# A change to a kernel

A Trainium2 kernel in raw Bass. Each change is traced through the code before it is run; then its result is given, and at the end why.

## The inputs

From the reference program:

~~~python
kernel_name = 'mk_adj_ffn_d2_adj_r2_b4b8c9'
~~~

The reference program's inputs, by name, type and shape:

~~~text
x: float32 [4096, 256]
adj: float32 [4096, 4096]
L0_gnn_W: float32 [256, 256]
L0_gnn_b: float32 [256]
L0_ffn_Wg: float32 [256, 8]
L0_ffn_bg: float32 [8]
L0_ffn_W1: float32 [8, 256, 1024]
L0_ffn_b1: float32 [8, 1024]
L0_ffn_W2: float32 [8, 1024, 256]
L0_ffn_b2: float32 [8, 256]
L1_gnn_W: float32 [256, 256]
L1_gnn_b: float32 [256]
~~~

## The kernel

This version passes the check below. Parts that the changes do not touch are left out, as marked.

~~~python
import concourse.bass as bass
from concourse import mybir
P = 128
T = 4096
NT = T // P
D = 256
DC = D // P
F = 1024
FC = F // P
E = 8
G = 8
NG = NT // G
SWEEP = 1024
NS = T // SWEEP
OT = SWEEP // P
# ... lines 16 to 22 stand in the diff
SR = SLOT // P
MAX_SLOTS = (2 * T + E * (SLOT - 1)) // SLOT
MAX_PAIRS = (MAX_SLOTS + 1) // 2
BLOCKS = 2 * MAX_PAIRS * SR
WS = 64.0
YS = 256.0
EPS = 1e-5
F32 = mybir.dt.float32
F16 = mybir.dt.float16
# ... lines 32 to 35 left out
AX = mybir.AxisListType.X
ds = bass.ds
UNITS = 2 * E * DC
W2_UNIT0 = E * DC
# ... lines 40 to 46 left out
FLAG = 1.875
SUM_SCALE = 0.25
SUM2_SCALE = 1.0 / 512
W0C = D + 2 + E
class Steps:
    def __init__(self, eng, sem, base=0):
        self.eng, self.sem, self.base, self.n = eng, sem, base, 0
    def did(self, ins):
        ins.then_inc(self.sem, 1)
        self.n += 1
    def wait(self):
        self.eng.wait_ge(self.sem, self.base + self.n)
    def link(self, ins):
        self.did(ins)
        self.wait()
def program(nc, x, adjT, W0, b0, Wg, bg, W1, b1t, W2, b2, WL, bL, identity, upper, out):
    ln_rows = nc.dram_tensor("ln_rows", [T + P, ROW], F32, kind="Internal").ap()
    x_rows = nc.dram_tensor("x_rows", [T + P, D], F32, kind="Internal").ap()
    end = nc.sbuf_usable_end - 32
    bottom = -(-nc.sbuf_base // 64) * 64
    X_AT = (end - NT * D * 4) // 64 * 64
    W_AT = X_AT + NT * D * 4 - UNITS * 2 * 1024 * 2
    size = {F32: 4, F16: 2, I32: 4, I16: 2}
    class Region:
        def __init__(self, at, top):
            self.at, self.top = at, top
        def __call__(self, name, shape, dt):
            n = size[dt]
            for k in shape[1:]:
                n *= k
            t = nc.alloc_sbuf_tensor_at(name, shape, dt, offset=self.at)
            self.at += -(-n // 64) * 64
            assert self.at <= self.top, (name, self.at, self.top)
            return t
    keep = Region(bottom, W_AT)
    ident = keep("ident", [P, P], F32)
    ident16 = keep("ident16", [P, P], F16)
    before = keep("before", [P, P], F32)
# ... lines 85 to 87 left out
    zeros16 = keep("zeros16", [P, P], F16)
    bL_all = keep("bL_all", [P, D], F32)
    bg_all = keep("bg_all", [P, E], F32)
    w0s = keep("w0s", [P, 2, DC, W0C], F16)
    wLs = keep("wLs", [P, 2, DC, D], F16)
# ... lines 93 to 95 left out
    val_i = keep("val_i", [P, NT], I32)
    val = keep("val", [P, NT], F32)
# ... lines 98 to 105 left out
    stats = keep("stats", [P, G, 6], F32)
    mv = keep("mv", [P, G, 2], F32)
    carry = keep("carry", [P, 2], F32)
    ve = keep("ve", [P, G], F32)
    std = keep("std", [P, G], F32)
    rstd = keep("rstd", [P, G], F32)
    nt1 = keep("nt1", [P, G], F32)
    nt2 = keep("nt2", [P, G], F32)
    degp = keep("degp", [P, NS, NT], F32)
    rdeg = keep("rdeg", [P, NT], F32)
    dinv = keep("dinv", [P, NT], F32)
# ... lines 117 to 121 left out
    WORK_AT = keep.at
    x_sb = Region(X_AT, end)("x_sb", [P, NT, D], F32)
    experts = Region(W_AT, end)("experts", [P, UNITS, 2, 1024], F16)
    work = Region(WORK_AT, W_AT)
    agg = work("agg", [P, NT, D], F32)
    AFTER_AGG = work.at
    HALF_UNIT = 512
    w1_flat = experts[:, 0:W2_UNIT0, :, :].rearrange("p u h (k f) -> p (u h k) f", f=HALF_UNIT)
    def w1_part(half, h):
        return w1_flat[:, ds(half * 2 + h, 1), :].rearrange("p a f -> p (a f)")
# ... lines 132 to 137 stand in the diff
    def sem(name):
        if name not in sems:
            sems[name] = nc.alloc_semaphore(name)
        return sems[name]
    def tile_stats(v, st, b, row):
# ... lines 143 to 175 stand in the diff
            for left, right in ((hi, 0), (lo, 0), (hi, 1)):
                last = pe.matmul(dst, left[:, c, cols], w[:, right, c, 0:width], start=(k == 0), stop=(k == 3 * DC - 1))
                k += 1
        return last
    def flags_of(tile):
        return tile.bitcast(F16).rearrange("p (i two) -> p i two", two=2)[:, :, 1]
    w = Region(W_AT + W2_UNIT0 * 4096, X_AT)
    feat0 = w("feat0", [P, NT, 2, D], F16)
    w = Region(X_AT, end)
    adj_f = [w(f"adj_f{b}", [P, SWEEP], F32) for b in range(RING)]
    adj_0 = [flags_of(adj_f[b][:, :]) for b in range(RING)]
# ... lines 187 to 228 left out
    row = w("row", [P, 2, NT], F32)
# ... lines 230 to 256 left out
    adj_v = adjT.rearrange("(j p) i -> j p i", p=P)
    W1_unit = W1.rearrange("e (c p) f -> (e c) p f", p=P)
    mine = lambda s: pb[4 * (s % 2):4 * (s % 2) + 4]
    other = lambda s: pb[4 * ((s + 1) % 2):4 * ((s + 1) % 2) + 4]
# ... lines 261 to 264 left out
    for s, at in ((0, range(5, 30, 8)), (1, range(4, 30, 5)), (2, range(4, 30, 5))):
# ... lines 266 to 282 left out
    XT_FROM, ROWS_OUT_AT, ROWS_OUT_LAST = 14, 4, 20
    PIECES = ((0, 2), (2, 6), (8, 8), (16, 8), (24, 8))
    with nc.Block() as block:
        @block.sync
        def _(sp):
            def load_unit(u):
                sp.wait_ge(sem("unit_lo"), u + 1)
                sp.dma_start(unit_f[u % 2][:, :], W1_unit[u]).then_inc(sem(f"unit_loaded{u % 2}"), 16)
            for s in range(NS):
                for j in range(NT):
                    sp.wait_ge(sem("adj_used"), s * NT + j + 1)
                    sp.wait_ge(sem("deg_ready"), s * NT + j + 1)
                    sp.dma_start(adj_f[j % RING][:, :], adj_v[j, :, s * SWEEP:(s + 1) * SWEEP]).then_inc(sem(f"adj_full{j % RING}"), 16)
# ... lines 296 to 462 left out
            def low_sums(s):
                for k in range(4):
                    ib, c = k // DC, k % DC
                    v.wait_ge(sem("sum_hi_ready"), s * 4 + k + 1)
                    v.scalar_tensor_tensor(out=sum_lo[:, c, ib * HALF_SWEEP:(ib + 1) * HALF_SWEEP], in0=mine(s)[k][:, :],
                                           scalar=SUM_SCALE, in1=sum_hi[:, c, ib * HALF_SWEEP:(ib + 1) * HALF_SWEEP],
                                           op0=ALU.mult, op1=ALU.subtract).then_inc(sem("sum_lo_ready"), 1)
# ... lines 470 to 839 left out
        def _(pe):
            pe.sem_inc(sem("adj_used"), RING)
            def tile_sums(s, j):
                pe.wait_ge(sem(f"adj_full{j % RING}"), (s * (NT // RING) + j // RING) * 16 + 16)
                if s == 0:
                    pe.wait_ge(sem("hid_lo_ready"), j + 1 + 2)
                for h in range(2):
                    for c in range(DC):
                        for ib in range(IB):
                            last = pe.matmul(mine(s)[ib * DC + c][:, :], feat0[:, j, h, c * P:(c + 1) * P],
                                             adj_0[j % RING][:, ib * HALF_SWEEP:(ib + 1) * HALF_SWEEP],
                                             start=(j == 0 and h == 0), stop=(j == NT - 1 and h == 1))
                last.then_inc(sem("adj_used"), 1)
            def rows_out(n, bank):
                k = n % OT
                project(pe, bank[:, 0:W0C], sum_hi, sum_lo, slice(k * P, (k + 1) * P), w0s, W0C).then_inc(sem("agg_ps_ready"), 1)
            def transpose_row(n):
# ... lines 857 to 863 left out
                last.then_inc(sem("xT_ps_ready"), 1)
            def gate_row(n):
# ... lines 866 to 873 left out
                last.then_inc(sem("xT_used"), 1)
            def weight_work(j):
                if j == 10:
# ... lines 877 to 879 left out
                    last.then_inc(sem("wg_sum_ready"), 1)
                if j == 16:
                    pe.wait_ge(sem("b0_loaded"), 16)
                    pe.wait_ge(sem("wgc_ready"), 1)
                    for kc in range(DC):
                        for c in range(DC):
                            last = pe.transpose(pb[7][:, kc * D + c * P:kc * D + (c + 1) * P], w_f[:, 0, c, kc * P:(kc + 1) * P], ident[:, :])
                    last.then_inc(sem("w0T_ps_ready"), 1)
                if j == 28:
                    pe.wait_ge(sem("w0T_ready"), 1)
                    for c in range(DC):
                        for kc in range(DC):
                            last = pe.matmul(pb[7][:, c * E:(c + 1) * E], w0T[:, kc, c * P:(c + 1) * P], wgc[:, kc, :],
                                             start=(kc == 0), stop=(kc == DC - 1))
                    last.then_inc(sem("w0g_ps_ready"), 1)
# ... lines 895 to 909 left out
            for s in range(1, NS):
# ... lines 911 to 913 left out
                else:
                    pe.wait_ge(sem("agg_taken"), (s - 1) * OT + 4)
                at = ROWS_OUT_LAST if s == NS - 1 else ROWS_OUT_AT
# ... lines 917 to 929 left out
            pe.wait_ge(sem("x1_ready"), (NS - 1) * OT)
            for k in range(OT):
                pe.wait_ge(sem("sum_lo_ready"), (NS - 1) * 4 + k // 4 * DC + DC)
# ... lines 933 to 935 left out
            pe.wait_ge(sem("tail_taken"), OT)
# ... lines 937 to 941 left out
            pe.matmul(pb[1][:, 0:NT * E], ones16[:, :], chosen[1], start=False, stop=True).then_inc(sem("ranks_ready"), 1)
# ... lines 943 to 952 left out
    act_h = [w(f"act_h{i}", [P, 2, FC, SLOT], F16) for i in range(2)]
# ... lines 954 to 958 left out
    y_f = w("y_f", [P, SR, D], F32)
    b2_all = w("b2_all", [P, E, D], F32)
    UH = 1024 // D
    with nc.Block() as block:
        @block.sync
# ... lines 964 to 969 stand in the diff
            more = pool.value_load(table[0:1, MORE_PAIRS:MORE_PAIRS + 1], min_val=T // SLOT - 1, max_val=MAX_PAIRS - 1)
            def gather(i, indices, at):
                for r in range(SR):
                    pool.indirect_dma_start(rows[i][:, r, :], None, ln_rows[:, :],
                                            bass.IndirectOffsetOnAxis(ap=indices[:, at + r:at + r + 1], axis=0)
                                            ).then_inc(sem(f"rows_loaded{i}"), 16)
            def add_rows(i, r):
                pool.indirect_dma_start(x_rows[:, :], bass.IndirectOffsetOnAxis(ap=token[i][:, r:r + 1], axis=0),
                                        y[i][:, r, :], None, compute_op=ALU.add).then_inc(sem("landed"), 16)
            def landed_until(s, r):
                pool.wait_ge(sem("landed"), (s * SR + r) * 16 + 16)
                pool.sem_inc(sem("waited"), 1)
            def take_tokens(s, i):
                pool.tensor_copy(token[i][:, :], tokens[:, ds(s * SR, (AHEAD + 1) * SR)]).then_inc(sem("token_ready"), 1)
                pool.wait_ge(sem("token_ready"), s + 1 + 1)
            def scaled(s):
                pool.wait_ge(sem("y_scaled"), (s + 2) * SR)
                pool.sem_inc(sem("waited"), 1)
# ... lines 988 to 998 left out
            with pool.Fori(0, more) as pr:
                for k in range(2):
# ... lines 1001 to 1005 left out
                    pool.sem_inc(sem("waited"), 1)
# ... lines 1007 to 1012 left out
                    pool.sem_inc(sem("y_free"), 1)
# ... lines 1014 to 1024 left out
            pool.sem_inc(sem("slots_done"), 1)
        @block.tensor
        def _(pe):
            pe.sem_inc(sem("rT_ps_ready"), 1)
            pe.sem_inc(sem("y_ps_ready"), 2)
            more = pe.value_load(table[0:1, MORE_PAIRS:MORE_PAIRS + 1], min_val=T // SLOT - 1, max_val=MAX_PAIRS - 1)
            def transposes(i):
                dst = pb[i][:, :].bitcast(F16).rearrange("p (h c n) -> p h c n", h=2, c=DC)
                for h in range(2):
                    for c in range(DC):
                        for r in range(SR):
                            last = pe.transpose(dst[:, h, c, r * P:(r + 1) * P],
                                                rows[i][:, r, 0:D].bitcast(F16)[:, h * D + c * P:h * D + (c + 1) * P], ident16[:, :])
                last.then_inc(sem("rT_ps_ready"), 1)
            def expert_of(s):
                return pe.value_load(table[0:1, ds(s, 1)], min_val=0, max_val=E - 1)
            def first_layer(s, i):
                e = expert_of(s)
                pe.wait_ge(sem("rT_ready"), s + 1 + 1)
                for q in range(FQ):
# ... lines 1045 to 1054 left out
                    last.then_inc(sem("act_ps_ready"), 1)
# ... lines 1056 to 1059 left out
            def second_layer(s, i):
                e = expert_of(s)
                pe.wait_ge(sem("y_taken"), s + 1 + 1)
                pe.wait_ge(sem("w2_parts"), e * 2 + 2)
# ... lines 1064 to 1073 left out
                last.then_inc(sem("y_ps_ready"), 1)
# ... lines 1075 to 1089 left out
        def _(a):
            a.sem_inc(sem("act_f_ready"), FQ)
            a.activation(warm[:, :], std[:, :], ACT.Gelu)
            more = a.value_load(table[0:1, MORE_PAIRS:MORE_PAIRS + 1], min_val=T // SLOT - 1, max_val=MAX_PAIRS - 1)
            with a.Fori(0, more + 1) as pr:
                for i in range(2):
                    s = pr * 2 + i
                    e = a.value_load(table[0:1, ds(s, 1)], min_val=0, max_val=E - 1)
                    for q in range(FQ):
                        a.wait_ge(sem("act_ps_ready"), s * FQ + q + 1)
                        a.wait_ge(sem("act_h_ready"), s * FQ + q + 1)
                        for k in range(2):
                            last = a.activation(act_f[q][:, k, :], pb[2 + q][:, k * SLOT:(k + 1) * SLOT], ACT.Gelu,
                                                bias=b1_sb[:, ds(e * FC + (2 * q + k), 1)], scale=1.0 / WS)
                        last.then_inc(sem("act_f_ready"), 1)
        @block.vector
        def _(v):
            v.sem_inc(sem("rT_ready"), 1)
            v.sem_inc(sem("act_h_ready"), FQ)
            v.sem_inc(sem("y_taken"), 2)
            v.sem_inc(sem("y_scaled"), SR)
# ... lines 1111 to 1129 left out
            def split_late(k):
                v.wait_ge(sem("late_hi"), k + 1)
                v.scalar_tensor_tensor(out=experts[:, LATE_UNIT0 + k, 1, :], in0=late_stage[k][:, :], scalar=WS,
                                       in1=experts[:, LATE_UNIT0 + k, 0, :], op0=ALU.mult, op1=ALU.subtract
                                       ).then_inc(sem("w2_parts"), 1)
            def take_y(s, i):
# ... lines 1136 to 1139 left out
                for r in range(SR):
                    last = v.scalar_tensor_tensor(out=y_f[:, r, :], in0=pb[6 + r][:, 0:D], scalar=1.0 / WS,
                                                  in1=b2_all[:, ds(e, 1), :].rearrange("p a d -> p (a d)"),
                                                  op0=ALU.mult, op1=ALU.add)
                last.then_inc(sem("y_taken"), 1)
# ... lines 1145 to 1149 left out
            v.sem_inc(sem("w2_parts"), LATE_UNIT0 - W2_UNIT0)
# ... lines 1151 to 1156 left out
            with v.Fori(0, more) as pr:
                for k in range(2):
                    s = pr * 2 + (k + 1)
                    split_hidden(s, (k + 1) % 2)
                    next_rows(s + 1, k)
                    take_y(s - 1, k)
# ... lines 1163 to 1184 stand in the diff
    hot = w("hot", [P, G, 3 * 16], F32)
    top = w("top", [P, G, 3], F32)
    idx = w("idx", [P, G, 3], F32)
    idx_i = w("idx_i", [P, G, 3], I32)
    val = w("val", [P, G], F32)
    val_i = w("val_i", [P, G], I32)
    sh_i = w("sh_i", [P, 2, G], I32)
    sh_f = w("sh_f", [P, 2, G], F32)
    flag = w("flag", [P, G, 3], F32)
    act2 = w("act2", [P, 2, G], F32)
    res = w("res", [P, G], F32)
    res_i = w("res_i", [P, G], I32)
    nib_i = w("nib_i", [P, G, 2], I32)
# ... lines 1198 to 1252 stand in the diff
                v.tensor_scalar(root_in[:, :], cnt[:, :], 1e-30, None, ALU.max).then_inc(sem("cnt_ready"), 1)
                v.wait_ge(sem("cnt_root"), 1)
                st.link(v.reciprocal(dinv[:, :], root[:, :]))
                st.link(v.tensor_tensor(square[:, :], dinv[:, :], dinv[:, :], ALU.mult))
                st.link(v.tensor_tensor(root[:, :], square[:, :], root_in[:, :], ALU.mult))
                st.link(v.tensor_scalar(square[:, :], root[:, :], -0.5, 1.5, ALU.mult, ALU.add))
                st.link(v.tensor_tensor(root[:, :], square[:, :], dinv[:, :], ALU.mult))
                st.link(v.scalar_tensor_tensor(out=dinv[:, :], in0=cnt[:, :], scalar=0.0, in1=root[:, :],
# ... lines 1261 to 1454 stand in the diff
    from concourse.bass_utils import run_bass_kernel_spmd
    arrays = {
        "x": np.asarray(x),
        "adjT": np.asarray(adj).T,
        "W0": np.asarray(L0_gnn_W), "b0": np.asarray(L0_gnn_b),
        "Wg": np.asarray(L0_ffn_Wg), "bg": np.asarray(L0_ffn_bg),
# ... lines 1461 to 1463 left out
        "WL": np.asarray(L1_gnn_W).T, "bL": np.asarray(L1_gnn_b),
# ... lines 1465 to 1474 left out
~~~

## The check

Each version is built for the chip and then run in the instruction-level simulator with its race detector on. The run must end, and the outputs must be finite and agree with the reference within bounds. A version can fail by a data race, a semaphore race, a deadlock, NaN or inf, wrong values, a read of memory that it has not written, or a refusal by the build. The simulator fills memory that was never written with NaN and refuses most reads of bytes that still belong to an earlier tile. The race detector takes semaphore waits and drains, with what follows from them, as order. Queue order serves between TensorE's matmuls and transposes, except in the row-tile case below; on another engine it does not order a compute instruction's write after an earlier compute instruction's read, whatever the distance. It also counts as data races, when nothing orders them, two engines on one PSUM bank and 32-partition quadrant, reads included; two matmuls from different row tiles of one tiling mode into one bank and quadrant; and two Pool instructions in which different Q7 cores both read or both write the same 16 partitions, the cores being counted from each operand's start partition. A wait on an engine's compute instruction covers its earlier compute instructions. Most reads of SBUF or PSUM bytes last written under another tensor's name are refused, padding included.

## Change 1, to the kernel above

~~~diff
--- before.py
+++ after.py
@@ -16,7 +16,7 @@
 RING = 8
 NJG = NT // RING
 RING2 = 16
-NJG2 = NT // RING2
+EARLY = 4
 HALF_SWEEP = 512
 IB = SWEEP // HALF_SWEEP
 SLOT = 256
@@ -132,6 +132,7 @@
     stage = [Region(X_AT + 16384 + k * 4096, end)(f"stage{k}", [P, 1024], F32) for k in range(MIDDLE_RING)]
     late_stage = [Region(W_AT - 16384 + k * 4096, W_AT)(f"late_stage{k}", [P, 1024], F32) for k in range(UNITS - LATE_UNIT0)]
     LATE_AT = W_AT - 16384
+    adj_early = [Region(LATE_AT + k * 4096, W_AT)(f"adj_early{k}", [P, SWEEP], F32) for k in range(EARLY)]
     W2_u = W2.rearrange("e (h f p) d -> (e h) p f d", p=P, f=FC // 2)
     pb = [nc.alloc_psum_tensor(f"bank{i}", [P, 512], F32) for i in range(8)]
     sems = {}
@@ -143,33 +144,9 @@
         st.wait()
         st.did(v.memset(carry[:, 0:1], 0.0))
         st.did(v.bn_stats(stats[:, b, :], row))
-    def norm_stats(v, st, tile, tag, turn):
-        if tile is not None:
-            st.did(v.memset(carry[:, 0:1], 0.0))
-            for b in range(G):
-                st.did(v.bn_stats(stats[:, b, :], tile(b)))
-        st.wait()
-        st.did(v.memset(carry[:, 1:2], 0.0))
-        for b in range(G):
-            st.did(v.bn_aggr(mv[:, b, :], stats[:, b, :]))
-        st.wait()
-        v.tensor_scalar(ve[:, :], mv[:, :, 1], EPS, None, ALU.add).then_inc(sem(tag + "var_ready"), 1)
-        v.wait_ge(sem(tag + "std_ready"), turn + 1)
-        st.link(v.reciprocal(rstd[:, :], std[:, :]))
-        st.link(v.tensor_tensor(nt1[:, :], rstd[:, :], rstd[:, :], ALU.mult))
-        st.link(v.tensor_tensor(nt2[:, :], nt1[:, :], ve[:, :], ALU.mult))
-        st.link(v.tensor_scalar(nt1[:, :], nt2[:, :], -0.5, 1.5, ALU.mult, ALU.add))
-        st.link(v.tensor_tensor(nt2[:, :], nt1[:, :], rstd[:, :], ALU.mult))
-        st.link(v.tensor_copy(rstd[:, :], nt2[:, :]))
-    NORM_STEPS = 2 * G + 8
-    NORM_STEPS_TILEWISE = NORM_STEPS - 1 + G
     def norm_root(a, tag, turn):
         a.wait_ge(sem(tag + "var_ready"), turn + 1)
         a.activation(std[:, :], ve[:, :], ACT.Sqrt).then_inc(sem(tag + "std_ready"), 1)
-    def transpose_tile(pe, src, dst):
-        for c in range(DC):
-            last = pe.transpose(dst[:, c * P:(c + 1) * P], src[:, c * P:(c + 1) * P], ident[:, :])
-        return last
     def project(pe, dst, hi, lo, cols, w, width):
         k = 0
         for c in range(DC):
@@ -964,6 +941,9 @@
         def _(sp):
             sp.dma_start(b2_all[:, :, :].rearrange("p e n -> p (e n)"), b2.rearrange("(a e) n -> a (e n)", a=1).partition_broadcast(P)
                          ).then_inc(sem("b2_loaded"), 16)
+            sp.wait_ge(sem("w2_parts"), UNITS - W2_UNIT0)
+            for j in range(EARLY):
+                sp.dma_start(adj_early[j][:, :], adj_v[j, :, 0:SWEEP]).then_inc(sem(f"adj_g_full{j}"), 16)
         @block.gpsimd
         def _(pool):
             pool.sem_inc(sem("y_free"), 2)
@@ -1163,22 +1143,27 @@
             split_hidden(more * 2 + 1, 1)
             take_y(more * 2, 0)
             take_y(more * 2 + 1, 1)
-    w = Region(WORK_AT, X_AT)
+    w = Region(WORK_AT, LATE_AT)
     feat = w("feat", [P, NT, 2, D], F16)
-    adj_g = [w(f"adj_g{b}", [P, SWEEP], F32) for b in range(RING2)]
-    adj_1 = [flags_of(adj_g[b][:, :]) for b in range(RING2)]
     agg_hi = w("agg_hi", [P, DC, SWEEP], F16)
     agg_lo = w("agg_lo", [P, DC, SWEEP], F16)
+    w = Region(W_AT, X_AT)
+    adj_g = adj_early + [w(f"adj_g{b}", [P, SWEEP], F32) for b in range(EARLY, RING2)]
+    adj_1 = [flags_of(adj_g[b][:, :]) for b in range(RING2)]
     scale = w("scale", [P, G], F32)
     scaled = w("scaled", [P, 2, D], F32)
-    eye = w("eye", [P, P], F16)
+    grow = w("grow", [P, P], F32)
     dinv_y = w("dinv_y", [P, NT], F32)
     cnt = w("cnt", [P, NT], F32)
     root_in = w("root_in", [P, NT], F32)
     root = w("root", [P, NT], F32)
     square = w("square", [P, NT], F32)
     proj = w("proj", [P, 2, D], F32)
-    z = w("z", [P, G, D], F32)
+    made = [w(f"made{i}", [P, G, D], F32) for i in range(2)]
+    factor = w("factor", [P, G], F32)
+    shift = w("shift", [P, G], F32)
+    LOOKED = 112
+    z = w("z", [P, G, LOOKED], F32)
     rank = w("rank", [P, 3 * 16], F32)
     step16_i = w("step16_i", [P, 16], I32)
     step16 = w("step16", [P, 16], F32)
@@ -1198,55 +1183,83 @@
     nib = w("nib", [P, G, 2], F32)
     add32 = w("add32", [P, G, 2, 16], F32)
     out_v = out.rearrange("(n p) d -> p n d", p=P)
+    x2_v = x_rows[0:T, :].rearrange("(n p) d -> p n d", p=P)
     MARK, OP_SHL, OP_SHR, ALU_LO, OUTPUT_LO = 0, 39, 40, 64, 128
-    assert OT == G and NJG2 == 2 and OT == 4 * NJG2
-    OUT_AT = (4, 7, 10, 13)
+    assert ALU_LO + 48 == LOOKED
+    GROUPS = ((0, 8), (8, 8), (16, 8), (24, 4), (28, 4))
+    LAST_GROUP = len(GROUPS) - 1
+    assert sum(tiles for _, tiles in GROUPS) == NT
+    ROWS_FROM = 3
+    last_banks = [pb[k] for k in (2, 3, 6, 7)]
+    def halves(s):
+        return GROUPS[s][1] * P // HALF_SWEEP
+    def sums_before(s):
+        return sum(halves(i) * DC for i in range(s))
+    def slot_of(s, j):
+        return (s * NT + j) % RING2
+    def loads_of(s, j):
+        return ((s * NT + j) // RING2 + 1) * 16
+    def own(s, j):
+        return GROUPS[s][0] <= j < GROUPS[s][0] + GROUPS[s][1]
+    def bank_of(s, k):
+        return last_banks[k] if s == LAST_GROUP else other(s + 1)[k % 4]
     with nc.Block() as block:
         @block.sync
         def _(sp):
-            for g in range(NG):
-                sp.dma_start(x_sb[:, g * G:(g + 1) * G, :], x_rows[g * G * P:(g + 1) * G * P, :].rearrange("(n p) d -> p n d", p=P)
-                             ).then_inc(sem(f"x2_loaded{g}"), 16)
-            for s in range(NS):
-                with sp.Fori(0, NJG2) as jg:
-                    for b in range(RING2):
-                        sp.wait_ge(sem("adj_g_used"), jg * RING2 + (s * NT + b + 1))
-                        sp.dma_start(adj_g[b][:, :], adj_v[ds(jg * RING2 + b, 1), :, s * SWEEP:(s + 1) * SWEEP]
-                                     .rearrange("a p i -> p (a i)")).then_inc(sem(f"adj_g_full{b}"), 16)
-            sp.wait_ge(sem("out_ready"), NG)
-            sp.wait_ge(sem("rest_added"), 2 * NG)
-            sp.dma_start(out_v[:, (NG - 1) * G:, :], x_sb[:, (NG - 1) * G:, :]).then_inc(sem("last_stored"), 16)
+            def load_x2(g):
+                at, tiles = PIECES[g]
+                sp.dma_start(x_sb[:, at:at + tiles, :], x2_v[:, at:at + tiles, :]).then_inc(sem(f"x_loaded{g}"), 16)
+            def load_tile(s, j):
+                at, tiles = GROUPS[s]
+                sp.wait_ge(sem("adj_g_used"), s * NT + j + 1)
+                sp.dma_start(adj_g[slot_of(s, j)][:, 0:tiles * P], adj_v[j, :, at * P:(at + tiles) * P]
+                             ).then_inc(sem(f"adj_g_full{slot_of(s, j)}"), 16)
+            load_x2(0)
+            for g in range(1, len(PIECES)):
+                load_x2(g)
+                if g < 4:
+                    for j in range(g * 4, g * 4 + 4):
+                        load_tile(0, j)
+            for s in range(len(GROUPS)):
+                for j in range(16 if s == 0 else 0, NT):
+                    load_tile(s, j)
+            at, tiles = GROUPS[LAST_GROUP]
+            sp.wait_ge(sem("out_ready"), LAST_GROUP + 1)
+            sp.dma_start(out_v[:, at:at + tiles, :], made[LAST_GROUP % 2][:, 0:tiles, :]).then_inc(sem("last_stored"), 16)
             sp.wait_ge(sem("last_stored"), 16)
         @block.gpsimd
         def _(pool):
             pool.iota(step16_i[:, :], [[1, 16]], base=0, channel_multiplier=0).then_inc(sem("step16_ready"), 1)
-            def add_rest(g):
-                pool.wait_ge(sem("z_ready"), g + 1)
-                for cols in (slice(0, OUTPUT_LO), slice(OUTPUT_LO + 32, D)):
-                    rest = x_sb[:, g * G:(g + 1) * G, cols]
-                    pool.tensor_tensor(rest, rest, z[:, :, cols], ALU.add).then_inc(sem("rest_added"), 1)
-            def store(g):
-                pool.wait_ge(sem("out_ready"), g + 1)
-                pool.wait_ge(sem("rest_added"), 2 * g + 2)
-                pool.dma_start(out_v[:, g * G:(g + 1) * G, :], x_sb[:, g * G:(g + 1) * G, :]).then_inc(sem("out_stored"), 16)
+            def add_self(s, t):
+                k = t - GROUPS[s][0]
+                square_block = adj_g[slot_of(s, t)][:, k * P:(k + 1) * P]
+                pool.wait_ge(sem(f"adj_g_full{slot_of(s, t)}"), loads_of(s, t))
+                pool.tensor_tensor(square_block, square_block, grow[:, :], ALU.mult).then_inc(sem("self_scaled"), 1)
+                pool.wait_ge(sem("self_scaled"), t + 1)
+                pool.tensor_tensor(square_block, square_block, ident[:, :], ALU.add).then_inc(sem("self_added"), 1)
+            def store(s):
+                at, tiles = GROUPS[s]
+                pool.wait_ge(sem("out_ready"), s + 1)
+                pool.dma_start(out_v[:, at:at + tiles, :], made[s % 2][:, 0:tiles, :]).then_inc(sem("out_stored"), 16)
             pool.sem_inc(sem("feat_ready"), 2)
-            with pool.Fori(0, NT // 2) as h:
-                for i in range(2):
-                    n = h * 2 + i
-                    pool.wait_ge(sem("feat_hi_ready"), n + 1)
-                    pool.sem_inc(sem("waited"), 1)
-                    pool.tensor_tensor(feat[:, ds(n, 1), 1, :].rearrange("p a d -> p (a d)"), scaled[:, i, :],
-                                       feat[:, ds(n, 1), 0, :].rearrange("p a d -> p (a d)"), ALU.subtract
-                                       ).then_inc(sem("feat_ready"), 1)
-            for g in range(NG - 1):
-                add_rest(g)
-                store(g)
-            add_rest(NG - 1)
-            pool.wait_ge(sem("out_stored"), 16 * (NG - 1))
+            pool.wait_ge(sem("grow_ready"), 1)
+            for n in range(NT):
+                if own(0, n):
+                    add_self(0, n)
+                pool.wait_ge(sem("feat_hi_ready"), n + 1)
+                pool.tensor_tensor(feat[:, n, 1, :], scaled[:, n % 2, :], feat[:, n, 0, :], ALU.subtract
+                                   ).then_inc(sem("feat_ready"), 1)
+            for s in range(1, len(GROUPS)):
+                at, tiles = GROUPS[s]
+                for t in range(at, at + tiles):
+                    add_self(s, t)
+                store(s - 1)
+            pool.wait_ge(sem("out_stored"), 16 * LAST_GROUP)
         @block.vector
         def _(v):
             v.sem_inc(sem("proj_ready"), 4)
             v.sem_inc(sem("x3_ready"), 2)
+            v.tensor_scalar(grow[:, :], ident[:, :], 254.0, 1.0, ALU.mult, ALU.add).then_inc(sem("grow_ready"), 1)
             def count_roots():
                 st = Steps(v, sem("v_root"))
                 st.link(v.tensor_scalar(cnt[:, :], tail[:, :, 0], 1.0 / (FLAG * SUM_SCALE), 1.0, ALU.mult, ALU.add))
@@ -1261,194 +1274,181 @@
                                                op0=ALU.is_gt, op1=ALU.mult))
             count_roots()
             st = Steps(v, sem("v_const2"))
-            v.tensor_scalar(eye[:, :], ident[:, :], FLAG, None, ALU.mult).then_inc(sem("eye_ready"), 1)
             st.did(v.tensor_scalar(dinv_y[:, :], dinv[:, :], 1.0 / (YS * FLAG * SUM2_SCALE * WS), None, ALU.mult))
             v.wait_ge(sem("step16_ready"), 1)
             st.link(v.tensor_copy(step16[:, :], step16_i[:, :]))
             for k in range(3):
                 st.did(v.tensor_scalar(rank[:, k * 16:(k + 1) * 16], step16[:, :], -1.0, 16.0, ALU.mult, ALU.add))
             st.wait()
+            def factors(st, tiles, tag, turn):
+                part = slice(0, tiles)
+                st.wait()
+                st.did(v.memset(carry[:, 1:2], 0.0))
+                for b in range(tiles):
+                    st.did(v.bn_aggr(mv[:, b, :], stats[:, b, :]))
+                st.wait()
+                v.tensor_scalar(ve[:, part], mv[:, part, 1], EPS, None, ALU.add).then_inc(sem(tag + "var_ready"), 1)
+                v.wait_ge(sem(tag + "std_ready"), turn + 1)
+                st.link(v.reciprocal(rstd[:, part], std[:, part]))
+                st.link(v.tensor_tensor(nt1[:, part], rstd[:, part], rstd[:, part], ALU.mult))
+                st.link(v.tensor_tensor(nt2[:, part], nt1[:, part], ve[:, part], ALU.mult))
+                st.link(v.tensor_scalar(nt1[:, part], nt2[:, part], -0.5, 1.5, ALU.mult, ALU.add))
+                st.link(v.tensor_tensor(rstd[:, part], nt1[:, part], rstd[:, part], ALU.mult))
             def low_sums(s):
-                for k in range(4):
+                for k in range(halves(s) * DC):
                     ib, c = k // DC, k % DC
-                    v.wait_ge(sem("agg_hi_ready"), s * 4 + k + 1)
+                    v.wait_ge(sem("agg_hi_ready"), sums_before(s) + k + 1)
                     v.scalar_tensor_tensor(out=agg_lo[:, c, ib * HALF_SWEEP:(ib + 1) * HALF_SWEEP], in0=mine(s)[k][:, :],
                                            scalar=SUM2_SCALE, in1=agg_hi[:, c, ib * HALF_SWEEP:(ib + 1) * HALF_SWEEP],
                                            op0=ALU.mult, op1=ALU.subtract).then_inc(sem("agg_lo_ready"), 1)
-            def add_bias(n, i, bank):
+            def add_bias(n, bank):
                 v.wait_ge(sem("proj_ps_ready"), n + 1)
                 v.wait_ge(sem("x3_ready"), n + 1)
-                v.scalar_tensor_tensor(out=proj[:, i, :], in0=bank, scalar=dinv_y[:, ds(n, 1)], in1=bL_all[:, :],
+                v.scalar_tensor_tensor(out=proj[:, n % 2, :], in0=bank[:, 0:D], scalar=dinv_y[:, n:n + 1], in1=bL_all[:, :],
                                        op0=ALU.mult, op1=ALU.add).then_inc(sem("proj_ready"), 1)
-            def add_relu(n, i):
+            def add_relu(n):
                 v.wait_ge(sem("proj_ready"), n + 1 + 4)
-                row = x_sb[:, ds(n, 1), :].rearrange("p a d -> p (a d)")
-                v.scalar_tensor_tensor(out=row, in0=proj[:, i, :], scalar=0.0, in1=row, op0=ALU.max, op1=ALU.add
-                                       ).then_inc(sem("x3_ready"), 1)
-            def finish_rows(g, st, tilewise=False):
-                n = g * G
-                v.wait_ge(sem("x3_ready"), n + G + 2)
-                norm_stats(v, st, None if tilewise else lambda b: x_sb[:, n + b, :], "n3_", g)
-                if g:
-                    v.wait_ge(sem("rest_added"), 2 * g)
-                for b in range(G):
-                    st.did(v.tensor_scalar(z[:, b, :], x_sb[:, n + b, :], mv[:, b, 0:1], rstd[:, b:b + 1],
+                v.scalar_tensor_tensor(out=x_sb[:, n, :], in0=proj[:, n % 2, :], scalar=0.0, in1=x_sb[:, n, :],
+                                       op0=ALU.max, op1=ALU.add).then_inc(sem("x3_ready"), 1)
+            def finish_rows(s, st):
+                n, tiles = GROUPS[s]
+                part = slice(0, tiles)
+                factors(st, tiles, "n3_", s)
+                if s:
+                    v.wait_ge(sem("out_made"), n)
+                st.link(v.tensor_scalar(factor[:, part], rstd[:, part], 1.0, None, ALU.add))
+                v.scalar_tensor_tensor(out=shift[:, part], in0=mv[:, part, 0], scalar=-1.0, in1=rstd[:, part],
+                                       op0=ALU.mult, op1=ALU.mult).then_inc(sem("factors_ready"), 1)
+                for b in range(tiles):
+                    st.did(v.tensor_scalar(z[:, b, :], x_sb[:, n + b, 0:LOOKED], mv[:, b, 0:1], rstd[:, b:b + 1],
                                            ALU.subtract, ALU.mult))
                 st.wait()
-                v.sem_inc(sem("z_ready"), 1)
-                yield
-                st.link(v.scalar_tensor_tensor(out=hot[:, :, :], in0=z[:, :, ALU_LO:ALU_LO + 48], scalar=0.5,
-                                               in1=rank[:, :].unsqueeze(1).broadcast_to([P, G, 48]),
+                hot_s, top_s, idx_s, idx_is = hot[:, part, :], top[:, part, :], idx[:, part, :], idx_i[:, part, :]
+                st.link(v.scalar_tensor_tensor(out=hot_s, in0=z[:, part, ALU_LO:ALU_LO + 48], scalar=0.5,
+                                               in1=rank[:, :].unsqueeze(1).broadcast_to([P, tiles, 48]),
                                                op0=ALU.is_gt, op1=ALU.mult))
-                st.link(v.tensor_reduce(top[:, :, :], hot[:, :, :].rearrange("p g (t k) -> p g t k", t=3), AX, ALU.max))
-                st.link(v.tensor_scalar(idx[:, :, :], top[:, :, :], -1.0, 16.0, ALU.mult, ALU.add))
-                st.link(v.scalar_tensor_tensor(out=idx_i[:, :, :], in0=top[:, :, :], scalar=0.0, in1=idx[:, :, :],
-                                               op0=ALU.is_gt, op1=ALU.mult))
-                st.link(v.tensor_copy(idx[:, :, :], idx_i[:, :, :]))
-                st.link(v.scalar_tensor_tensor(out=val_i[:, :], in0=idx[:, :, 1], scalar=16.0, in1=idx[:, :, 0],
+                st.link(v.tensor_reduce(top_s, hot_s.rearrange("p g (t k) -> p g t k", t=3), AX, ALU.max))
+                st.link(v.tensor_scalar(idx_s, top_s, -1.0, 16.0, ALU.mult, ALU.add))
+                st.link(v.scalar_tensor_tensor(out=idx_is, in0=top_s, scalar=0.0, in1=idx_s, op0=ALU.is_gt, op1=ALU.mult))
+                st.link(v.tensor_copy(idx_s, idx_is))
+                st.link(v.scalar_tensor_tensor(out=val_i[:, part], in0=idx[:, part, 1], scalar=16.0, in1=idx[:, part, 0],
                                                op0=ALU.mult, op1=ALU.add))
-                st.did(v.tensor_tensor(sh_i[:, 0, :], val_i[:, :], idx_i[:, :, 2], ALU.logical_shift_left))
-                st.did(v.tensor_tensor(sh_i[:, 1, :], val_i[:, :], idx_i[:, :, 2], ALU.logical_shift_right))
-                yield
-                st.did(v.tensor_scalar(flag[:, :, 0], z[:, :, MARK], 0.5, None, ALU.is_gt))
-                st.did(v.tensor_scalar(flag[:, :, 1:3], z[:, :, OP_SHL:OP_SHR + 1], 0.5, None, ALU.is_gt))
+                st.did(v.tensor_tensor(sh_i[:, 0, part], val_i[:, part], idx_i[:, part, 2], ALU.logical_shift_left))
+                st.did(v.tensor_tensor(sh_i[:, 1, part], val_i[:, part], idx_i[:, part, 2], ALU.logical_shift_right))
+                st.did(v.tensor_scalar(flag[:, part, 0], z[:, part, MARK], 0.5, None, ALU.is_gt))
+                st.did(v.tensor_scalar(flag[:, part, 1:3], z[:, part, OP_SHL:OP_SHR + 1], 0.5, None, ALU.is_gt))
                 st.wait()
-                st.link(v.tensor_single_scalar(sh_i[:, 0, :], sh_i[:, 0, :], 255, ALU.bitwise_and))
-                st.did(v.tensor_copy(sh_f[:, :, :], sh_i[:, :, :]))
-                st.did(v.tensor_tensor(act2[:, 0, :], flag[:, :, 0], flag[:, :, 1], ALU.mult))
-                st.link(v.tensor_tensor(act2[:, 1, :], flag[:, :, 0], flag[:, :, 2], ALU.mult))
-                st.link(v.tensor_tensor(val[:, :], act2[:, 0, :], act2[:, 1, :], ALU.is_lt))
-                st.link(v.tensor_tensor(res[:, :], act2[:, 0, :], sh_f[:, 0, :], ALU.mult))
-                st.link(v.tensor_tensor(sh_f[:, 0, :], val[:, :], sh_f[:, 1, :], ALU.mult))
-                st.link(v.tensor_tensor(res[:, :], res[:, :], sh_f[:, 0, :], ALU.add))
-                st.link(v.tensor_scalar(res_i[:, :], res[:, :], 0.0, 255.0, ALU.max, ALU.min))
-                st.did(v.tensor_single_scalar(nib_i[:, :, 0], res_i[:, :], 15, ALU.bitwise_and))
-                st.did(v.tensor_single_scalar(nib_i[:, :, 1], res_i[:, :], 4, ALU.arith_shift_right))
-                st.link(v.tensor_tensor(act2[:, 0, :], act2[:, 0, :], val[:, :], ALU.add))
-                st.did(v.tensor_scalar(act2[:, 1, :], act2[:, 0, :], 2.0, None, ALU.mult))
-                st.link(v.tensor_copy(nib[:, :, :], nib_i[:, :, :]))
-                yield
-                st.link(v.tensor_tensor(add32[:, :, :, :], step16[:, :].unsqueeze(1).unsqueeze(1).broadcast_to([P, G, 2, 16]),
-                                        nib[:, :, :].unsqueeze(3).broadcast_to([P, G, 2, 16]), ALU.is_equal))
-                flat = add32[:, :, :, :].rearrange("p g t k -> p g (t k)")
-                st.link(v.tensor_tensor(flat, flat, act2[:, 1, :].unsqueeze(2).broadcast_to([P, G, 32]), ALU.mult))
-                st.link(v.tensor_tensor(z[:, :, OUTPUT_LO:OUTPUT_LO + 32], z[:, :, OUTPUT_LO:OUTPUT_LO + 32], flat, ALU.add))
-                hit = slice(OUTPUT_LO, OUTPUT_LO + 32)
-                st.link(v.tensor_tensor(x_sb[:, n:n + G, hit], x_sb[:, n:n + G, hit], z[:, :, hit], ALU.add))
-                v.sem_inc(sem("out_ready"), 1)
-            for g in range(NG):
-                n = g * G
-                st = Steps(v, sem("v_norm2"), g * (NORM_STEPS + 1))
-                v.wait_ge(sem(f"x2_loaded{g}"), 16)
-                norm_stats(v, st, lambda b: x_sb[:, n + b, :], "n2_", g)
-                st.link(v.scalar_tensor_tensor(out=scale[:, :], in0=rstd[:, :], scalar=YS, in1=dinv[:, n:n + G],
+                st.link(v.tensor_single_scalar(sh_i[:, 0, part], sh_i[:, 0, part], 255, ALU.bitwise_and))
+                st.did(v.tensor_copy(sh_f[:, :, part], sh_i[:, :, part]))
+                st.did(v.tensor_tensor(act2[:, 0, part], flag[:, part, 0], flag[:, part, 1], ALU.mult))
+                st.link(v.tensor_tensor(act2[:, 1, part], flag[:, part, 0], flag[:, part, 2], ALU.mult))
+                st.link(v.tensor_tensor(val[:, part], act2[:, 0, part], act2[:, 1, part], ALU.is_lt))
+                st.link(v.tensor_tensor(res[:, part], act2[:, 0, part], sh_f[:, 0, part], ALU.mult))
+                st.link(v.tensor_tensor(sh_f[:, 0, part], val[:, part], sh_f[:, 1, part], ALU.mult))
+                st.link(v.tensor_tensor(res[:, part], res[:, part], sh_f[:, 0, part], ALU.add))
+                st.link(v.tensor_scalar(res_i[:, part], res[:, part], 0.0, 255.0, ALU.max, ALU.min))
+                st.did(v.tensor_single_scalar(nib_i[:, part, 0], res_i[:, part], 15, ALU.bitwise_and))
+                st.did(v.tensor_single_scalar(nib_i[:, part, 1], res_i[:, part], 4, ALU.arith_shift_right))
+                st.link(v.tensor_tensor(act2[:, 0, part], act2[:, 0, part], val[:, part], ALU.add))
+                st.did(v.tensor_scalar(act2[:, 1, part], act2[:, 0, part], 2.0, None, ALU.mult))
+                st.link(v.tensor_copy(nib[:, part, :], nib_i[:, part, :]))
+                st.link(v.tensor_tensor(add32[:, part, :, :], step16[:, :].unsqueeze(1).unsqueeze(1).broadcast_to([P, tiles, 2, 16]),
+                                        nib[:, part, :].unsqueeze(3).broadcast_to([P, tiles, 2, 16]), ALU.is_equal))
+                flat = add32[:, part, :, :].rearrange("p g t k -> p g (t k)")
+                st.link(v.tensor_tensor(flat, flat, act2[:, 1, part].unsqueeze(2).broadcast_to([P, tiles, 32]), ALU.mult))
+                hit = made[s % 2][:, part, OUTPUT_LO:OUTPUT_LO + 32]
+                v.wait_ge(sem("out_made"), n + tiles)
+                v.tensor_tensor(hit, hit, flat, ALU.add).then_inc(sem("out_ready"), 1)
+            st = Steps(v, sem("v_norm2"))
+            for g, (at, tiles) in enumerate(PIECES):
+                v.wait_ge(sem(f"x_loaded{g}"), 32)
+                st.wait()
+                st.did(v.memset(carry[:, 0:1], 0.0))
+                for b in range(tiles):
+                    st.did(v.bn_stats(stats[:, b, :], x_sb[:, at + b, :]))
+                factors(st, tiles, "n2_", g)
+                st.link(v.scalar_tensor_tensor(out=scale[:, 0:tiles], in0=rstd[:, 0:tiles], scalar=YS, in1=dinv[:, at:at + tiles],
                                                op0=ALU.mult, op1=ALU.mult))
-                assert st.n == NORM_STEPS + 1
-                for k in range(G):
-                    v.wait_ge(sem("feat_ready"), n + k + 1)
-                    v.tensor_scalar(scaled[:, k % 2, :], x_sb[:, n + k, :], mv[:, k, 0:1], scale[:, k:k + 1],
+                for k in range(tiles):
+                    v.wait_ge(sem("feat_ready"), at + k + 1)
+                    v.tensor_scalar(scaled[:, (at + k) % 2, :], x_sb[:, at + k, :], mv[:, k, 0:1], scale[:, k:k + 1],
                                     ALU.subtract, ALU.mult).then_inc(sem("scaled_ready"), 1)
-            st3 = Steps(v, sem("v_norm3"))
-            for s in range(1, NS):
-                low_sums(s - 1)
-                with v.Fori(0, NJG2) as jg:
-                    for m in range(5):
-                        if m < 4:
-                            add_bias(jg * 4 + ((s - 1) * OT + m), m % 2, other(s)[m][:, 0:D])
-                        if m:
-                            add_relu(jg * 4 + ((s - 1) * OT + m - 1), (m - 1) % 2)
-                for _ in finish_rows(s - 1, st3):
-                    pass
-            low_sums(NS - 1)
-            n = (NS - 1) * OT
-            st = st3
-            for k in range(OT + 2):
-                if k < OT:
-                    add_bias(n + k, k % 2, (other(NS - 1) + mine(NS - 1))[k][:, 0:D])
-                if 1 <= k <= OT:
-                    add_relu(n + k - 1, (k - 1) % 2)
-                if k >= 2:
-                    v.wait_ge(sem("x3_ready"), n + k - 2 + 1 + 2)
-                    tile_stats(v, st, k - 2, x_sb[:, n + k - 2, :])
-            for _ in finish_rows(NS - 1, st, tilewise=True):
-                pass
+            st = Steps(v, sem("v_norm3"))
+            for s, (n, tiles) in enumerate(GROUPS):
+                low_sums(s)
+                for k in range(tiles + 2):
+                    if k < tiles:
+                        add_bias(n + k, bank_of(s, k))
+                    if 1 <= k <= tiles:
+                        add_relu(n + k - 1)
+                    if k >= 2:
+                        v.wait_ge(sem("x3_ready"), n + k - 2 + 1 + 2)
+                        tile_stats(v, st, k - 2, x_sb[:, n + k - 2, :])
+                finish_rows(s, st)
         @block.scalar
         def _(a):
             def high_sums(s):
                 a.wait_ge(sem("adj_g_used"), (s + 1) * NT + RING2)
-                if s == 0:
-                    a.wait_ge(sem("eye_added"), 1)
-                else:
-                    a.wait_ge(sem("proj_ps_ready"), s * OT)
-                for k in range(4):
+                if s:
+                    a.wait_ge(sem("proj_ps_ready"), GROUPS[s][0])
+                for k in range(halves(s) * DC):
                     ib, c = k // DC, k % DC
                     a.activation(agg_hi[:, c, ib * HALF_SWEEP:(ib + 1) * HALF_SWEEP], mine(s)[k][:, :], ACT.Copy,
                                  scale=SUM2_SCALE).then_inc(sem("agg_hi_ready"), 1)
+            def make_rows(s):
+                n, tiles = GROUPS[s]
+                a.wait_ge(sem("factors_ready"), s + 1)
+                if s >= 2:
+                    a.wait_ge(sem("out_stored"), 16 * (s - 1))
+                for b in range(tiles):
+                    a.activation(made[s % 2][:, b, :], x_sb[:, n + b, :], ACT.Identity, bias=shift[:, b:b + 1], scale=factor[:, b:b + 1]
+                                 ).then_inc(sem("out_made"), 1)
             a.wait_ge(sem("cnt_ready"), 1)
             a.activation(root[:, :], root_in[:, :], ACT.Sqrt).then_inc(sem("cnt_root"), 1)
-            for g in range(NG):
-                n = g * G
+            for g, (at, tiles) in enumerate(PIECES):
                 norm_root(a, "n2_", g)
-                for k in range(G):
-                    a.wait_ge(sem("scaled_ready"), n + k + 1)
-                    a.copy(feat[:, n + k, 0, :], scaled[:, k % 2, :]).then_inc(sem("feat_hi_ready"), 1)
-            for s in range(NS):
+                for n in range(at, at + tiles):
+                    a.wait_ge(sem("scaled_ready"), n + 1)
+                    a.copy(feat[:, n, 0, :], scaled[:, n % 2, :]).then_inc(sem("feat_hi_ready"), 1)
+            for s in range(len(GROUPS)):
                 high_sums(s)
-                if s:
-                    norm_root(a, "n3_", s - 1)
-            norm_root(a, "n3_", NS - 1)
+                norm_root(a, "n3_", s)
+                make_rows(s)
         @block.tensor
         def _(pe):
             pe.sem_inc(sem("adj_g_used"), RING2)
-            pe.wait_ge(sem("eye_ready"), 1)
-            def open_sums(s):
-                for bank in mine(s):
-                    pe.matmul(bank[:, :], zeros16[:, :], zeros16[:, 0:1].broadcast_to([P, HALF_SWEEP]), start=True, stop=False,
-                              skip_group_check=True)
-            def add_self(s):
-                for k in range(OT):
-                    for h in range(2):
-                        for c in range(DC):
-                            last = pe.matmul(mine(s)[k * P // HALF_SWEEP * DC + c][:, k * P % HALF_SWEEP:k * P % HALF_SWEEP + P],
-                                             feat[:, s * OT + k, h, c * P:(c + 1) * P], eye[:, :],
-                                             start=False, stop=False, skip_group_check=True)
-                last.then_inc(sem("eye_added"), 1)
-            def tile_sums(s, jg, b):
-                pe.wait_ge(sem(f"adj_g_full{b}"), jg * 16 + (s * (16 * NJG2) + 16))
+            def tile_sums(s, j):
+                b = slot_of(s, j)
+                pe.wait_ge(sem(f"adj_g_full{b}"), loads_of(s, j))
                 if s == 0:
-                    pe.wait_ge(sem("feat_ready"), jg * RING2 + (b + 1 + 2))
+                    pe.wait_ge(sem("feat_ready"), j + 1 + 2)
+                if own(s, j):
+                    pe.wait_ge(sem("self_added"), j + 1)
                 for h in range(2):
                     for c in range(DC):
-                        for ib in range(IB):
-                            last = pe.matmul(mine(s)[ib * DC + c][:, :],
-                                             feat[:, ds(jg * RING2 + b, 1), h, c * P:(c + 1) * P].rearrange("p a d -> p (a d)"),
+                        for ib in range(halves(s)):
+                            last = pe.matmul(mine(s)[ib * DC + c][:, :], feat[:, j, h, c * P:(c + 1) * P],
                                              adj_1[b][:, ib * HALF_SWEEP:(ib + 1) * HALF_SWEEP],
-                                             start=False, stop=False, skip_group_check=True)
+                                             start=(j == 0 and h == 0), stop=(j == NT - 1 and h == 1))
                 last.then_inc(sem("adj_g_used"), 1)
-            def rows_out(cols, dst):
-                project(pe, dst, agg_hi, agg_lo, cols, wLs, D).then_inc(sem("proj_ps_ready"), 1)
-            for s in range(NS):
+            def rows_out(s, k):
+                project(pe, bank_of(s, k)[:, 0:D], agg_hi, agg_lo, slice(k * P, (k + 1) * P), wLs, D).then_inc(sem("proj_ps_ready"), 1)
+            for s in range(len(GROUPS)):
                 if s >= 2:
-                    pe.wait_ge(sem("proj_ready"), (s - 1) * OT + 4)
-                open_sums(s)
-                if s:
-                    add_self(s)
-                with pe.Fori(0, NJG2) as jg:
-                    for b in range(RING2):
-                        tile_sums(s, jg, b)
-                        if s and b in OUT_AT:
-                            m = OUT_AT.index(b)
-                            if m == 0:
-                                pe.wait_ge(sem("agg_lo_ready"), s * 4)
-                            pe.wait_ge(sem("proj_ready"), jg * 4 + ((s - 1) * OT + m + 1))
-                            rows_out(ds(jg * 4 * P + m * P, P), other(s)[m][:, 0:D])
-                if s == 0:
-                    add_self(s)
-            for k in range(OT):
-                pe.wait_ge(sem("agg_lo_ready"), (NS - 1) * 4 + k // 4 * DC + DC)
-                if k == 0:
-                    pe.wait_ge(sem("proj_ready"), (NS - 1) * OT + 4)
-                rows_out(slice(k * P, (k + 1) * P), (other(NS - 1) + mine(NS - 1))[k][:, 0:D])
+                    pe.wait_ge(sem("proj_ready"), GROUPS[s - 1][0] + 4)
+                for j in range(NT):
+                    tile_sums(s, j)
+                    k = j - ROWS_FROM
+                    if s and 0 <= k < GROUPS[s - 1][1]:
+                        if k == 0:
+                            pe.wait_ge(sem("agg_lo_ready"), sums_before(s))
+                        if k >= 4:
+                            pe.wait_ge(sem("proj_ready"), GROUPS[s - 1][0] + k + 1)
+                        rows_out(s - 1, k)
+            pe.wait_ge(sem("agg_lo_ready"), sums_before(len(GROUPS)))
+            pe.wait_ge(sem("proj_ready"), GROUPS[LAST_GROUP][0] + 4)
+            for k in range(GROUPS[LAST_GROUP][1]):
+                rows_out(LAST_GROUP, k)
 def kernel(x, adj, L0_gnn_W, L0_gnn_b, L0_ffn_Wg, L0_ffn_bg, L0_ffn_W1, L0_ffn_b1, L0_ffn_W2, L0_ffn_b2, L1_gnn_W, L1_gnn_b):
     import numpy as np
     import concourse.bacc as bacc
~~~

### Trace

1. Hunks in order.
 - `NJG2` becomes `EARLY = 4`.
 - `adj_early` is four [P,1024] F32 tensors at `LATE_AT`, over the `late_stage` bytes.
 - `norm_stats`, `NORM_STEPS` and `transpose_tile` go.
 - SP in the expert block waits on `w2_parts`, then loads four adjacency tiles.
 - The last phase is laid out again: `feat`/`agg_*` below `LATE_AT`; `adj_g`, `made`, `z` and the rest from `W_AT`.
 - Sweeps become five `GROUPS` of 8, 8, 8, 4, 4 row tiles.
 - The self term moves from PE `eye` matmuls to Pool `add_self`.
 - Final rows are made on ScalarE into `made[s % 2]` and stored by Pool on `out_stored`.

2. Does the early load overwrite live `late_stage` bytes? UNITS = 32 and W2_UNIT0 = 16. Four stages of 4096 fill 16384 bytes, so LATE_UNIT0 = 28. `w2_parts` gets 12 from the `sem_inc` plus one per `split_late`, 16 in all. SP waits for 16, and each `split_late` waited on `late_hi`. Closed for the printed readers; whether other expert buffers stop at `LATE_AT` is not printed.

3. Space. W_AT = X_AT + 32768 - 131072, so W_AT to X_AT is 98304 bytes. New contents: 12*4096 = 49152, `made` 16384, `z` 3584, `scaled` and `proj` 4096, the rest some 5 KiB, about 78 KiB. This fits. `feat` and `agg_*` take 40960 below `LATE_AT`; the total of `keep` cannot be formed.

4. Tile loads. `slot_of(0,0)` = 0 and `loads_of` = 16, met by the early load. (0,16) uses slot 0 with 32 and waits `adj_g_used` >= 17, which is 16 initial plus tile 0 done. (4,31) is index 159: slot 15, count 160, after index 143 is done. Groups 3 and 4 load 512 columns and PE reads `halves` = 1 times 512. Each slot has its own semaphore and one load in flight. Sound.

5. Is the self term right in flag form? `grow` is 255 on the diagonal and 1 off it. Diagonal 0 gives 1.0, whose upper half 0x3F80 is 1.875. Diagonal 1 gives 256.0, 0x4380, which is 3.75, twice FLAG. Off the diagonal nothing changes. Pool waits for the load, waits `self_scaled` between its two instructions, and PE waits `self_added >= j + 1` on own tiles. The next load follows PE's `adj_g_used`, so it follows Pool too. Values and order hold.

6. PSUM. Each bank holds one group, `start` at j = 0, h = 0. Rows of group s go into `mine(s)` after `agg_lo_ready`, with banks reused at k >= 4 after row k-4 is taken. Entering s = 2, PE waits `proj_ready` >= 12, i.e. 8 rows. Group 4 sums in banks 0 and 1; its rows go to 2, 3, 6, 7 after `proj_ready` >= 32, i.e. 28 rows taken. No engine meets PE in a bank.

7. Feature pieces. `PIECES` sums to 32. `scaled[n % 2]` is rewritten when `feat_ready` >= n+1, i.e. row n-2 is done. `mv` is rewritten by `bn_aggr` after an `st.wait` on later `bn_stats`, which covers the earlier reads. With two tiles, ScalarE still takes the root of all eight `ve` columns. Unwritten? `a.activation(warm[:, :], std[:, :], ACT.Gelu)` already reads all of `std` earlier, so its full width was produced before; the writes of `ve` itself are left out. `x_loaded{g}` waiting for 32 needs 16 from the first block, also left out.

8. Norm and output arithmetic. x*(1+rstd) - mean*rstd is x + z, and `flat` is added at columns 128 to 159. `z` is needed only up to column 112. `factor` and `shift` are rewritten after `out_made >= n`. `hit` waits `out_made` >= n+tiles. Values agree.

9. Deadlock? Pool does `add_self(1, 8..15)` before `store(0)`, and group 0's rows leave PE at j = 3 to 10 of sweep 1, so `out_ready` 1 can come. For s = 2 ScalarE waits on `store(0)`, which does not need `make_rows(2)`. Nothing cycles.

10. `made` has two buffers, so who protects a rewrite? `make_rows(s)` with s >= 2: `a.wait_ge(sem("out_stored"), 16 * (s - 1))`. For s = 2 that is 16, meant as store 0. The stores all use `.then_inc(sem("out_stored"), 16)`. Is store 1 held back until store 0 has landed, or until ScalarE's wait has passed? Before store 1, Pool waits only for `adj_g_full`, `self_scaled` in `add_self(2, 16..23)` and `out_ready >= 2`. `out_ready` 2 comes from VectorE after `out_made` >= 16, which are `make_rows(0)` and `make_rows(1)`; neither waits on `out_stored`. So both stores may be in flight, and store 1 is likely issued before `make_rows(2)` reaches its wait, a sweep later.

11. Can increments of store 1 meet that wait? The Trainium skill's page on DMA says that with two DMAs in flight on one semaphore, a wait for an intermediate multiple of 16 can pass before the earlier one has fully landed, as engines finish independently; it asks for one semaphore per in-flight slot. Ten increments from store 0 and six from store 1 make 16, and ScalarE then rewrites `made[0]` while store 0 reads it. s = 3 (32, with store 2) and s = 4 (48, with store 3) have the same shape. Before the change `out_stored` was waited on only for its full total, 48. Nothing printed closes this.

12. Weighing. Layout, flags, banks and ring counts hold. The one open place is `out_stored`: a threshold that increments of two unordered stores can meet. In real timing store 0 lands long before, so values would come out right; the fault is one for the race detector. If it takes same-queue DMA completions as ordered, the change would pass. The forecast is a semaphore race there.

Verdict before the run: it fails with a semaphore race (chance of passing: 42 in 100).

### Result

The version failed with a semaphore race.

~~~text
SemaphoreRace: Activation (I-9182) waits for semaphore $233 out_stored >= 16, which can be met by Pool (I-8019) (incremented it to 16) and also by Pool (I-8053) (incremented it to 32): on hardware the wait may pass after either.
~~~

## Trying a fix

Steps 10 and 11 found this fault: Activation's `out_stored >= 16` can count increments of the store that should bring 16 and of the next, bringing 32. A repair must order each store's increments after the earlier total; a Pool wait inside `store` does so for all thresholds without another semaphore.

~~~diff
--- before.py
+++ after.py
@@ -1241,4 +1241,6 @@
                 at, tiles = GROUPS[s]
                 pool.wait_ge(sem("out_ready"), s + 1)
+                if s:
+                    pool.wait_ge(sem("out_stored"), 16 * s)
                 pool.dma_start(out_v[:, at:at + tiles, :], made[s % 2][:, 0:tiles, :]).then_inc(sem("out_stored"), 16)
             pool.sem_inc(sem("feat_ready"), 2)
~~~

Pool now issues store s only after stores 0 to s-1 have brought `out_stored` to 16*s, so the waits for 16, 32 and 48 on ScalarE can count nothing later. Store completion depends on no later Pool work, so no cycle arises, and the final total stays 64. No memory or semaphore is added. The remaining risk is a second fault in the rewritten last phase that the first stop hid, likely in its tile ring or reused buffers. Chance of passing: 80 in 100.

The patched version passed the check.

The pass confirms the order that the wait in `store` adds; the patched version was not run on a chip. It cures the fault with more order than needed: Pool's stores of different buffers no longer overlap, and Pool is held. "A repair must order each store's increments after the earlier total" is false, since a semaphore per buffer would also do. "The final total stays 64" is true: 16 * `LAST_GROUP`. No other place needs mending.

## Why change 1 failed

The rule is that a wait that counts only part of the increments that several DMAs bring to one semaphore is safe only if later increments are ordered after that wait or after the increments it counted. The Trainium skill's DMA page gives the reason: a DMA's 16 counts come from engines that finish independently. Before the change, `x_sb` was stored in place, no output buffer was refilled, and only the full total was awaited. On a chip ScalarE could overwrite `made[0]` while store 0 still reads it.

The trace in hindsight. The forecast before the first run was right, by the real cause, and steps 10 and 11 decided it. Two details are inexact. The sizes in step 3 add up to about 78,500 bytes, which is under 77 KiB and not 78 KiB; they fit either way. Step 1 has Pool store the final rows, but SP stores the last group, on `last_stored`. Step 12's doubt, whether completions from one queue count as ordered, is settled for this wait: they do not. Its remark that real timing keeps the values right, so that the fault is one for the race detector, rests on nothing in the code: no printed line orders store 0's last reads before `make_rows(2)`. Step 2 rested on left-out expert buffers, step 7 on the left-out writer of `ve` and the first half of `x_loaded{g}`; the patched version keeps those lines, which shows that the check accepts them.

To carry over. When a wait counts only part of the increments that several DMAs bring to one semaphore, check whether a DMA that it does not count can be issued before that wait passes; if so, give each buffer its own semaphore, or issue the next DMA only after the earlier total has arrived.
